# A change to a kernel

A Trainium2 kernel in Tile. Each change is traced through the code before it is run; then its result is given, and at the end why.

## The inputs

From the reference program:

~~~python
kernel_name = 'mk_cond_seq_d1_seqx_r2_3b6518'
_drawn_inputs = setup_inputs
def setup_inputs(seed: int=0):
    np.random.seed(seed)
    _w = jnp.asarray
    def _rec_inputs():
        import jax
        import jax.numpy as jnp
        _rk = jax.random.key(seed)
        x = -0.000125 + 0.9999 * jax.random.normal(jax.random.fold_in(_rk, 1), (4, 1024, 1024), jnp.float32)
        _lenS = 1024 - jax.random.randint(jax.random.fold_in(_rk, 7), (4,), 0, max(1, 1024 // 4) + 1, jnp.int32)
        _lenS2 = 1024 - jax.random.randint(jax.random.fold_in(_rk, 8), (4,), 0, max(1, 1024 // 4) + 1, jnp.int32)
        cond_2048 = 0.00782532 + 1.00527 * jax.random.normal(jax.random.fold_in(_rk, 11), (4, 1024), jnp.float32)
        return (x, cond_2048)
    x, cond_2048 = _rec_inputs()
    def _L0_cond_setup():
        import jax, jax.numpy as jnp
        import numpy as np
        B, T, LATENT, FFN, TEMB = (4, 2048, 128, 512, 1024)
        D = 8 * LATENT
        LN_EPS = 1e-05
        def _layernorm(h, g, b):
            mu = jnp.mean(h, axis=-1, keepdims=True)
            var = jnp.mean(jnp.square(h - mu), axis=-1, keepdims=True)
            return (h - mu) * jax.lax.rsqrt(var + LN_EPS) * g + b
        key = jax.random.key(seed)
        ks = jax.random.split(key, 12)
        s1 = 1.0 / np.sqrt(LATENT)
        s2 = 1.0 / np.sqrt(FFN)
        sd = 1.0 / np.sqrt(D)
        st = 1.0 / np.sqrt(TEMB)
        return {'x': jax.random.normal(ks[0], (B, T, D), dtype=jnp.float32), 'emb': jax.random.normal(ks[1], (B, TEMB), dtype=jnp.float32), 'W1': jax.random.uniform(ks[2], (8, LATENT, FFN), jnp.float32, -s1, s1), 'b1': jax.random.uniform(ks[3], (8, FFN), jnp.float32, -s1, s1), 'W2': jax.random.uniform(ks[4], (8, FFN, LATENT), jnp.float32, -s2, s2), 'b2': jax.random.uniform(ks[5], (8, LATENT), jnp.float32, -s2, s2), 'emb_W': jax.random.uniform(ks[6], (TEMB, 2 * D), jnp.float32, -st, st), 'emb_b': jax.random.uniform(ks[7], (2 * D,), jnp.float32, -st, st), 'ln_g': jnp.ones((D,), jnp.float32), 'ln_b': jnp.zeros((D,), jnp.float32), 'out_W': jax.random.uniform(ks[8], (D, D), jnp.float32, -sd, sd), 'out_b': jax.random.uniform(ks[9], (D,), jnp.float32, -sd, sd)}
    _L0_cond_all = _L0_cond_setup()
    _L0_cond_in = {k: v for k, v in _L0_cond_all.items() if k in ('W1', 'b1', 'W2', 'b2', 'emb_W', 'emb_b', 'ln_g', 'ln_b', 'out_W', 'out_b')}
    del _L0_cond_all
    return {'x': x, 'cond_2048': cond_2048, 'L0_cond_W1': _L0_cond_in['W1'], 'L0_cond_b1': _L0_cond_in['b1'], 'L0_cond_W2': _L0_cond_in['W2'], 'L0_cond_b2': _L0_cond_in['b2'], 'L0_cond_emb_W': _L0_cond_in['emb_W'], 'L0_cond_emb_b': _L0_cond_in['emb_b'], 'L0_cond_ln_g': _L0_cond_in['ln_g'], 'L0_cond_ln_b': _L0_cond_in['ln_b'], 'L0_cond_out_W': _L0_cond_in['out_W'], 'L0_cond_out_b': _L0_cond_in['out_b']}
def setup_inputs(seed=0):
    import zlib
    import numpy as np
    out = dict(_drawn_inputs(seed))
    spreads = {'L0_cond_ln_g': (1.0, 0.2), 'L0_cond_ln_b': (0.0, 0.1)}
    factors = {'L0_cond_emb_b': 6.371, 'L0_cond_out_b': 3.407}
    for name, (base, spread) in spreads.items():
        noise = np.random.default_rng([zlib.crc32(name.encode()), seed]).standard_normal(out[name].shape)
        drawn = base * np.exp(spread * noise) if base else spread * noise
        out[name] = jnp.asarray(drawn.astype(out[name].dtype))
    for name, factor in factors.items():
        out[name] = (out[name] * factor).astype(out[name].dtype)
    return out
~~~

## The kernel

This version passes the check below.

~~~python
from contextlib import ExitStack
import numpy as np
import concourse.bass as bass
import concourse.tile as tile
from concourse import mybir
from concourse._compat import with_exitstack
from concourse.masks import make_identity
F32 = mybir.dt.float32
FR = mybir.dt.float32r
AF = mybir.ActivationFunctionType
ALU = mybir.AluOpType
P = 128
T = 512
NT = 8
NE = 8
NF = 4
LAG = 3
C_B1, C_B2, C_G, C_LB, C_EB, C_OB, C_CO, C_END = 0, 32, 40, 48, 56, 72, 80, 112
@with_exitstack
def fused_kernel(ctx: ExitStack, tc: tile.TileContext, xT, w12, embw, outw, prm, out):
    nc = tc.nc
    PS = bass.MemoryType.PSUM
    wp = ctx.enter_context(tc.tile_pool(name="wp", bufs=1))
    sb = ctx.enter_context(tc.tile_pool(name="sb", bufs=2))
    p1 = ctx.enter_context(tc.tile_pool(name="p1", bufs=3, space=PS))
    p2 = ctx.enter_context(tc.tile_pool(name="p2", bufs=2, space=PS))
    po = ctx.enter_context(tc.tile_pool(name="po", bufs=2, space=PS))
    pq = ctx.enter_context(tc.tile_pool(name="pq", bufs=1, space=PS))
    par = wp.tile([P, C_END], F32, name="par")
    nc.sync.dma_start(out=par, in_=prm)
    eps = wp.tile([P, 1], F32, name="eps")
    nc.vector.memset(eps, 1e-5)
    onef = wp.tile([P, P], F32, name="onef")
    nc.vector.memset(onef, 1.0 / 1024.0)
    ones = wp.tile([P, P], FR, name="ones")
    nc.vector.tensor_copy(ones, onef)
    w1h, w1l, w2h, w2l = [], [], [], []
    owh, owl = [], []
    def split(hi, lo, src, eng_hi, eng_lo):
        if eng_hi is nc.scalar:
            nc.scalar.copy(hi, src)
        else:
            eng_hi.tensor_copy(hi, src)
        eng_lo.tensor_tensor(lo, src, hi.bitcast(F32), ALU.subtract)
    def load_w(e):
        for i, (hs, ls, nm) in enumerate(((w1h, w1l, "w1"), (w2h, w2l, "w2"))):
            raw = sb.tile([P, 512], F32, tag="hi", bufs=8, name=f"raw_{nm}_{e}")
            nc.sync.dma_start(out=raw, in_=w12[e, :, i * 512 : (i + 1) * 512])
            h = wp.tile([P, 512], FR, tag=f"{nm}h{e}", name=f"{nm}h_{e}")
            l = wp.tile([P, 512], FR, tag=f"{nm}l{e}", name=f"{nm}l_{e}")
            split(h, l, raw, nc.vector, nc.vector if e == 0 else nc.gpsimd)
            hs.append(h)
            ls.append(l)
    def load_ow(n):
        h = wp.tile([P, 1024], FR, tag="ow", bufs=16, name=f"owh_{n}")
        l = wp.tile([P, 1024], FR, tag="ow", bufs=16, name=f"owl_{n}")
        for i in range(2):
            raw = sb.tile([P, 512], F32, tag="hi", bufs=8, name=f"raw_ow_{n}_{i}")
            nc.sync.dma_start(out=raw, in_=outw[n, :, i * 512 : (i + 1) * 512])
            c = slice(i * 512, (i + 1) * 512)
            split(h[:, c], l[:, c], raw, nc.vector, nc.gpsimd)
        owh.append(h)
        owl.append(l)
    xcs = {}
    xq = {}
    def load_x(i):
        t, e = divmod(i, NE)
        xc = sb.tile([P, T], F32, tag="xc", bufs=2, name=f"xc_{i}")
        nc.sync.dma_start(out=xc, in_=xT[t, e])
        xcs[i] = xc
    def split_x(i):
        xc = xcs.pop(i)
        xh = sb.tile([P, T], FR, tag="xh", bufs=2, name=f"xh_{i}")
        xl = sb.tile([P, T], FR, tag="xl", bufs=2, name=f"xl_{i}")
        split(xh, xl, xc, nc.scalar, nc.vector)
        xq[i] = (xh, xl)
    def prefetch(i):
        if i + 2 < NT * NE:
            load_x(i + 2)
        if i + 1 < NT * NE:
            split_x(i + 1)
    sc = wp.tile([P, 8, 4], F32, name="sc")
    emb_ps = {}
    def emb_begin():
        nc.scalar.activation(sc.rearrange("p a b -> p (a b)"), par[:, C_CO:C_END], AF.Silu)
        emb_ps[0] = pq.tile([P, 512], F32, tag="q", name="emb_ps")
    def emb_step(kc):
        ps = emb_ps[0]
        ews = []
        for hf in range(2):
            ew = wp.tile([P, 1024], F32, tag="ow", bufs=16, name=f"ew_{kc}_{hf}")
            nc.sync.dma_start(out=ew, in_=embw[kc, :, hf * 1024 : (hf + 1) * 1024])
            ews.append(ew)
        for j in range(4):
            nc.tensor.matmul(
                ps[32 * j : 32 * j + 4, :],
                sc[:, kc, :],
                ews[j // 2][:, (j % 2) * 512 : (j % 2) * 512 + 512],
                start=(kc == 0),
                stop=(kc == 7),
                tile_position=(0, 32 * j),
                skip_group_check=True,
            )
    AB = wp.tile([P, 2, 8, 4], F32, name="AB")
    def emb_end():
        ident = sb.tile([P, P], F32, tag="g", name="ident")
        make_identity(nc, ident)
        eo = sb.tile([P, 512], F32, tag="g", name="eo")
        nc.vector.memset(eo, 0.0)
        ps = emb_ps.pop(0)
        for j in range(4):
            nc.vector.tensor_copy(eo[32 * j : 32 * j + 4, :], ps[32 * j : 32 * j + 4, :])
        tp = pq.tile([P, 512], F32, tag="q", name="emb_tp")
        for c in range(4):
            nc.tensor.transpose(tp[:, c * 128 : (c + 1) * 128], eo[:, c * 128 : (c + 1) * 128], ident)
        ss = sb.tile([P, 2, 8, 4], F32, tag="ss", bufs=1, name="ss")
        for k in range(2):
            for j in range(2):
                jj = 2 * k + j
                src = tp.rearrange("p (c q) -> p c q", c=4)[:, :, 32 * jj : 32 * jj + 4]
                nc.vector.tensor_tensor(
                    ss[:, k, 4 * j : 4 * j + 4, :],
                    src,
                    par[:, C_EB + 8 * k + 4 * j : C_EB + 8 * k + 4 * j + 4].unsqueeze(2).to_broadcast([P, 4, 4]),
                    ALU.add,
                )
        s1 = sb.tile([P, 8, 4], F32, tag="s1", bufs=1, name="s1")
        nc.vector.tensor_scalar(s1, ss[:, 0], 1.0, None, ALU.add)
        nc.vector.tensor_tensor(
            AB[:, 0], s1, par[:, C_G : C_G + 8].unsqueeze(2).to_broadcast([P, 8, 4]), ALU.mult
        )
        tmp = sb.tile([P, 8, 4], F32, tag="s2", bufs=1, name="tmpab")
        nc.vector.tensor_tensor(
            tmp, s1, par[:, C_LB : C_LB + 8].unsqueeze(2).to_broadcast([P, 8, 4]), ALU.mult
        )
        nc.vector.tensor_tensor(AB[:, 1], tmp, ss[:, 1], ALU.add)
    ys = {}
    accs = {}
    def ffn(t, hook):
        y = []
        ys[t] = y
        q = []
        cur = {}
        def second(e, fc, hh, hl):
            if fc == 0:
                cur["ps"] = p2.tile([P, T], F32, tag="f2", name=f"f2_{t}_{e}")
            ps = cur["ps"]
            c = slice(fc * P, (fc + 1) * P)
            nc.tensor.matmul(ps, w2h[e][:, c], hh, start=(fc == 0), stop=False)
            nc.tensor.matmul(ps, w2l[e][:, c], hh, start=False, stop=False)
            nc.tensor.matmul(ps, w2h[e][:, c], hl, start=False, stop=(fc == NF - 1))
            if fc == NF - 1:
                y.append(sb.tile([P, T], F32, tag="y", bufs=18, name=f"y_{t}_{e}"))
                nc.scalar.activation(y[e], ps, AF.Identity, bias=par[:, C_B2 + e : C_B2 + e + 1])
                if e == 1:
                    a = sb.tile([P, T], F32, tag="acc", bufs=1, name=f"acc_{t}")
                    accs[t] = a
                    nc.gpsimd.tensor_tensor(a, y[0], y[1], ALU.add)
                elif e > 1:
                    eng = nc.gpsimd if e < NE - 1 else nc.vector
                    eng.tensor_tensor(accs[t], accs[t], y[e], ALU.add)
        for e in range(NE):
            i = t * NE + e
            prefetch(i)
            xh, xl = xq.pop(i)
            for fc in range(NF):
                ps = p1.tile([P, T], F32, tag="f1", name=f"f1_{i}_{fc}")
                c = slice(fc * P, (fc + 1) * P)
                nc.tensor.matmul(ps, w1h[e][:, c], xh, start=True, stop=False)
                nc.tensor.matmul(ps, w1l[e][:, c], xh, start=False, stop=False)
                nc.tensor.matmul(ps, w1h[e][:, c], xl, start=False, stop=True)
                g = sb.tile([P, T], F32, tag="g", name=f"g_{i}_{fc}")
                nc.scalar.activation(g, ps, AF.Gelu, bias=par[:, C_B1 + e * NF + fc : C_B1 + e * NF + fc + 1])
                hh = sb.tile([P, T], FR, tag="hh", bufs=4, name=f"hh_{i}_{fc}")
                hl = sb.tile([P, T], FR, tag="hl", bufs=4, name=f"hl_{i}_{fc}")
                split(hh, hl, g, nc.scalar if fc % 4 == 3 else nc.vector, nc.vector)
                q.append((e, fc, hh, hl))
                if len(q) > LAG:
                    second(*q.pop(0))
            hook(e)
        while q:
            second(*q.pop(0))
    his = {}
    def split_s(t, d):
        s = ys[t][d]
        h = sb.tile([P, T], FR, tag="hi", bufs=8, name=f"hi_{t}_{d}")
        lo = sb.tile([P, T], FR, tag="y", bufs=18, name=f"lo_{t}_{d}")
        split(h, lo, s, nc.vector, nc.vector)
        his[(t, d)] = (h, lo)
    def stat(t, src, nm):
        sh = sb.tile([P, T], FR, tag="hh", bufs=4, name=f"sh_{nm}_{t}")
        sl = sb.tile([P, T], FR, tag="hl", bufs=4, name=f"sl_{nm}_{t}")
        split(sh, sl, src, nc.vector, nc.vector)
        ps = pq.tile([P, T], F32, tag="q", name=f"q_{nm}_{t}")
        nc.tensor.matmul(ps, ones, sh, start=True, stop=False)
        nc.tensor.matmul(ps, ones, sl, start=False, stop=True)
        return ps
    def ln_a(t):
        y = ys[t]
        mu = stat(t, accs.pop(t), "m")
        acc = sb.tile([P, T], F32, tag="acc", bufs=1, name=f"accv_{t}")
        accs[t] = acc
        for e in range(NE):
            nc.vector.tensor_tensor(y[e], y[e], mu, ALU.subtract)
            if e == 0:
                nc.scalar.activation(acc, y[e], AF.Square)
            else:
                sq = sb.tile([P, T], F32, tag="g", name=f"sq_{t}_{e}")
                nc.scalar.activation(sq, y[e], AF.Square)
                nc.vector.tensor_tensor(acc, acc, sq, ALU.add)
    def ln_b(t):
        y = ys[t]
        b = t // 2
        var = stat(t, accs.pop(t), "v")
        sd = sb.tile([P, T], F32, tag="g", name=f"sd_{t}")
        nc.scalar.activation(sd, var, AF.Sqrt, bias=eps)
        r = sb.tile([P, T], F32, tag="acc", bufs=1, name=f"r_{t}")
        nc.vector.reciprocal(r, sd)
        for e in range(NE):
            nc.vector.tensor_tensor(y[e], y[e], r, ALU.mult)
            nc.scalar.activation(
                y[e],
                y[e],
                AF.Silu,
                bias=AB[:, 1, e, b : b + 1],
                scale=AB[:, 0, e, b : b + 1],
            )
    def out_blk(t, n):
        xr = sb.tile([P, T], F32, tag="xr", bufs=3, name=f"xr_{t}_{n}")
        nc.sync.dma_start(out=xr, in_=xT[t, n])
        ps = po.tile([P, T], F32, tag="o", name=f"o_{t}_{n}")
        for d in range(NE):
            c = slice(d * P, (d + 1) * P)
            hi, lo = his[(t, d)]
            nc.tensor.matmul(ps, owh[n][:, c], hi, start=(d == 0), stop=False)
            nc.tensor.matmul(ps, owl[n][:, c], hi, start=False, stop=False)
            nc.tensor.matmul(ps, owh[n][:, c], lo, start=False, stop=(d == NE - 1))
        nc.vector.scalar_tensor_tensor(
            xr, ps, par[:, C_OB + n : C_OB + n + 1], xr, ALU.add, ALU.add
        )
        nc.sync.dma_start(out=out[t, n], in_=xr)
    load_x(0)
    load_w(0)
    load_x(1)
    split_x(0)
    emb_begin()
    def hook0(e):
        if e + 1 < NE:
            load_w(e + 1)
        emb_step(e)
    def hook1(e):
        if e == 0:
            emb_end()
            ln_a(0)
        if e == 1:
            ln_b(0)
        load_ow(e)
        if e == NE - 1:
            for d in range(NE):
                split_s(0, d)
    for t in range(NT):
        if t == 0:
            ffn(0, hook0)
            continue
        if t == 1:
            ffn(1, hook1)
        else:
            ffn(t, lambda e: split_s(t - 1, e))
        out_blk(t - 1, 0)
        ln_a(t)
        for n in (1, 2, 3):
            out_blk(t - 1, n)
        ln_b(t)
        for n in (4, 5, 6, 7):
            out_blk(t - 1, n)
    for d in range(NE):
        split_s(NT - 1, d)
    for n in range(NE):
        out_blk(NT - 1, n)
def kernel(**inputs):
    import concourse.bacc as bacc
    from concourse.bass_utils import run_bass_kernel_spmd
    a = {k: np.asarray(v) for k, v in inputs.items()}
    x = a["x"].reshape(NT, T, NE, P)
    xT = np.ascontiguousarray(x.transpose(0, 2, 3, 1))
    w1 = a["L0_cond_W1"]
    w2 = a["L0_cond_W2"].reshape(NE, NF, P, P).transpose(0, 2, 1, 3).reshape(NE, P, 512)
    w12 = np.ascontiguousarray(np.concatenate([w1, w2], axis=2))
    embw = np.ascontiguousarray(a["L0_cond_emb_W"].reshape(8, P, 2048))
    outw = np.ascontiguousarray(
        a["L0_cond_out_W"].reshape(NE, P, NE, P).transpose(2, 1, 0, 3).reshape(NE, P, 1024)
    )
    col = lambda v: np.asarray(v).reshape(-1, P).T
    prm = np.ascontiguousarray(
        np.concatenate(
            [
                col(a["L0_cond_b1"]),
                col(a["L0_cond_b2"]),
                col(a["L0_cond_ln_g"]),
                col(a["L0_cond_ln_b"]),
                col(a["L0_cond_emb_b"]),
                col(a["L0_cond_out_b"]),
                a["cond_2048"].reshape(4, 8, P).transpose(2, 1, 0).reshape(P, 32),
            ],
            axis=1,
        )
    )
    arrays = {"xT": xT, "w12": w12, "embw": embw, "outw": outw, "prm": prm}
    nc = bacc.Bacc("TRN2", target_bir_lowering=False, num_devices=1, dynamic_dma_scratch_size=512)
    args = [
        nc.dram_tensor(k, v.shape, mybir.dt.from_np(v.dtype), kind="ExternalInput").ap() for k, v in arrays.items()
    ]
    o = nc.dram_tensor("out_0_dram", (NT, NE, P, T), F32, kind="ExternalOutput").ap()
    with tile.TileContext(nc) as tc:
        fused_kernel(tc, *args, o)
    r = run_bass_kernel_spmd(nc, [arrays], core_ids=[0])
    got = np.asarray(r.results[0]["out_0_dram"])
    return np.ascontiguousarray(got.transpose(0, 3, 1, 2).reshape(4, 1024, 1024))
~~~

## The check

Each version is built for the chip and then run in the instruction-level simulator with its race detector on. The run must end, and the outputs must be finite and agree with the reference within bounds. A version can fail by a data race, a semaphore race, a deadlock, NaN or inf, wrong values, a read of memory that it has not written, or a refusal by the build. The simulator fills memory that was never written with NaN and refuses most reads of bytes that still belong to an earlier tile. Tile gives a tile its slot at its first write; tiles of one tag take their slots in the order in which the code first writes them, while other ready work may be reordered; a deadlock over slots is found when the kernel is built.

## Change 1, to the kernel above

~~~diff
--- before.py
+++ after.py
@@ -27,13 +27,15 @@
     po = ctx.enter_context(tc.tile_pool(name="po", bufs=2, space=PS))
     pq = ctx.enter_context(tc.tile_pool(name="pq", bufs=1, space=PS))
     par = wp.tile([P, C_END], F32, name="par")
-    nc.sync.dma_start(out=par, in_=prm)
     eps = wp.tile([P, 1], F32, name="eps")
     nc.vector.memset(eps, 1e-5)
     onef = wp.tile([P, P], F32, name="onef")
     nc.vector.memset(onef, 1.0 / 1024.0)
     ones = wp.tile([P, P], FR, name="ones")
     nc.vector.tensor_copy(ones, onef)
+    HH_ACT = (3,)
+    SHI_ENG = nc.vector
+    ACC_ENG = lambda e: nc.gpsimd if e < NE - 1 else nc.vector
     w1h, w1l, w2h, w2l = [], [], [], []
     owh, owl = [], []
     def split(hi, lo, src, eng_hi, eng_lo):
@@ -102,15 +104,18 @@
                 skip_group_check=True,
             )
     AB = wp.tile([P, 2, 8, 4], F32, name="AB")
-    def emb_end():
-        ident = sb.tile([P, P], F32, tag="g", name="ident")
+    def emb_out():
+        ident = sb.tile([P, P], F32, tag="xr", bufs=3, name="ident")
         make_identity(nc, ident)
-        eo = sb.tile([P, 512], F32, tag="g", name="eo")
+        eo = sb.tile([P, 512], F32, tag="xr", bufs=3, name="eo")
         nc.vector.memset(eo, 0.0)
         ps = emb_ps.pop(0)
         for j in range(4):
             nc.vector.tensor_copy(eo[32 * j : 32 * j + 4, :], ps[32 * j : 32 * j + 4, :])
-        tp = pq.tile([P, 512], F32, tag="q", name="emb_tp")
+        emb_ps[1] = (ident, eo)
+    def emb_tr():
+        ident, eo = emb_ps.pop(1)
+        tp = po.tile([P, 512], F32, tag="o", name="emb_tp")
         for c in range(4):
             nc.tensor.transpose(tp[:, c * 128 : (c + 1) * 128], eo[:, c * 128 : (c + 1) * 128], ident)
         ss = sb.tile([P, 2, 8, 4], F32, tag="ss", bufs=1, name="ss")
@@ -136,96 +141,88 @@
         nc.vector.tensor_tensor(AB[:, 1], tmp, ss[:, 1], ALU.add)
     ys = {}
     accs = {}
-    def ffn(t, hook):
-        y = []
-        ys[t] = y
-        q = []
-        cur = {}
-        def second(e, fc, hh, hl):
-            if fc == 0:
-                cur["ps"] = p2.tile([P, T], F32, tag="f2", name=f"f2_{t}_{e}")
-            ps = cur["ps"]
-            c = slice(fc * P, (fc + 1) * P)
-            nc.tensor.matmul(ps, w2h[e][:, c], hh, start=(fc == 0), stop=False)
-            nc.tensor.matmul(ps, w2l[e][:, c], hh, start=False, stop=False)
-            nc.tensor.matmul(ps, w2h[e][:, c], hl, start=False, stop=(fc == NF - 1))
-            if fc == NF - 1:
-                y.append(sb.tile([P, T], F32, tag="y", bufs=18, name=f"y_{t}_{e}"))
-                nc.scalar.activation(y[e], ps, AF.Identity, bias=par[:, C_B2 + e : C_B2 + e + 1])
-                if e == 1:
-                    a = sb.tile([P, T], F32, tag="acc", bufs=1, name=f"acc_{t}")
-                    accs[t] = a
-                    nc.gpsimd.tensor_tensor(a, y[0], y[1], ALU.add)
-                elif e > 1:
-                    eng = nc.gpsimd if e < NE - 1 else nc.vector
-                    eng.tensor_tensor(accs[t], accs[t], y[e], ALU.add)
-        for e in range(NE):
-            i = t * NE + e
-            prefetch(i)
-            xh, xl = xq.pop(i)
-            for fc in range(NF):
-                ps = p1.tile([P, T], F32, tag="f1", name=f"f1_{i}_{fc}")
-                c = slice(fc * P, (fc + 1) * P)
-                nc.tensor.matmul(ps, w1h[e][:, c], xh, start=True, stop=False)
-                nc.tensor.matmul(ps, w1l[e][:, c], xh, start=False, stop=False)
-                nc.tensor.matmul(ps, w1h[e][:, c], xl, start=False, stop=True)
-                g = sb.tile([P, T], F32, tag="g", name=f"g_{i}_{fc}")
-                nc.scalar.activation(g, ps, AF.Gelu, bias=par[:, C_B1 + e * NF + fc : C_B1 + e * NF + fc + 1])
-                hh = sb.tile([P, T], FR, tag="hh", bufs=4, name=f"hh_{i}_{fc}")
-                hl = sb.tile([P, T], FR, tag="hl", bufs=4, name=f"hl_{i}_{fc}")
-                split(hh, hl, g, nc.scalar if fc % 4 == 3 else nc.vector, nc.vector)
-                q.append((e, fc, hh, hl))
-                if len(q) > LAG:
-                    second(*q.pop(0))
-            hook(e)
-        while q:
-            second(*q.pop(0))
     his = {}
+    fq = {}
+    def f1(t, i):
+        e, fc = divmod(i, NF)
+        k = t * NE + e
+        if fc == 0:
+            prefetch(k)
+        xh, xl = xq[k] if fc < NF - 1 else xq.pop(k)
+        ps = p1.tile([P, T], F32, tag="f1", name=f"f1_{t}_{i}")
+        c = slice(fc * P, (fc + 1) * P)
+        nc.tensor.matmul(ps, w1h[e][:, c], xh, start=True, stop=False)
+        nc.tensor.matmul(ps, w1l[e][:, c], xh, start=False, stop=False)
+        nc.tensor.matmul(ps, w1h[e][:, c], xl, start=False, stop=True)
+        g = sb.tile([P, T], F32, tag="g", name=f"g_{t}_{i}")
+        nc.scalar.activation(g, ps, AF.Gelu, bias=par[:, C_B1 + i : C_B1 + i + 1])
+        hh = sb.tile([P, T], FR, tag="hh", bufs=4, name=f"hh_{t}_{i}")
+        hl = sb.tile([P, T], FR, tag="hl", bufs=4, name=f"hl_{t}_{i}")
+        split(hh, hl, g, nc.scalar if fc in HH_ACT else nc.vector, nc.vector)
+        fq[(t, i)] = (hh, hl)
+    f2ps = {}
+    def f2(t, i):
+        e, fc = divmod(i, NF)
+        hh, hl = fq.pop((t, i))
+        if fc == 0:
+            f2ps[t] = p2.tile([P, T], F32, tag="f2", name=f"f2_{t}_{e}")
+        ps = f2ps[t]
+        c = slice(fc * P, (fc + 1) * P)
+        nc.tensor.matmul(ps, w2h[e][:, c], hh, start=(fc == 0), stop=False)
+        nc.tensor.matmul(ps, w2l[e][:, c], hh, start=False, stop=False)
+        nc.tensor.matmul(ps, w2h[e][:, c], hl, start=False, stop=(fc == NF - 1))
+        if fc == NF - 1:
+            y = sb.tile([P, T], F32, tag="y", bufs=18, name=f"y_{t}_{e}")
+            ys[(t, e)] = y
+            nc.scalar.activation(y, ps, AF.Identity, bias=par[:, C_B2 + e : C_B2 + e + 1])
+            if e == 1:
+                accs[t] = sb.tile([P, T], F32, tag="acc", bufs=1, name=f"acc_{t}")
+                ACC_ENG(e).tensor_tensor(accs[t], ys[(t, 0)], y, ALU.add)
+            elif e > 1:
+                ACC_ENG(e).tensor_tensor(accs[t], accs[t], y, ALU.add)
     def split_s(t, d):
-        s = ys[t][d]
+        s = ys[(t, d)]
         h = sb.tile([P, T], FR, tag="hi", bufs=8, name=f"hi_{t}_{d}")
         lo = sb.tile([P, T], FR, tag="y", bufs=18, name=f"lo_{t}_{d}")
-        split(h, lo, s, nc.vector, nc.vector)
+        split(h, lo, s, nc.vector if t == 0 else SHI_ENG, nc.vector)
         his[(t, d)] = (h, lo)
-    def stat(t, src, nm):
+    def stat_split(t, nm):
+        src = accs.pop(t)
         sh = sb.tile([P, T], FR, tag="hh", bufs=4, name=f"sh_{nm}_{t}")
         sl = sb.tile([P, T], FR, tag="hl", bufs=4, name=f"sl_{nm}_{t}")
         split(sh, sl, src, nc.vector, nc.vector)
+        return sh, sl
+    def stat_mm(t, nm, hl):
         ps = pq.tile([P, T], F32, tag="q", name=f"q_{nm}_{t}")
-        nc.tensor.matmul(ps, ones, sh, start=True, stop=False)
-        nc.tensor.matmul(ps, ones, sl, start=False, stop=True)
+        nc.tensor.matmul(ps, ones, hl[0], start=True, stop=False)
+        nc.tensor.matmul(ps, ones, hl[1], start=False, stop=True)
         return ps
-    def ln_a(t):
-        y = ys[t]
-        mu = stat(t, accs.pop(t), "m")
-        acc = sb.tile([P, T], F32, tag="acc", bufs=1, name=f"accv_{t}")
-        accs[t] = acc
-        for e in range(NE):
-            nc.vector.tensor_tensor(y[e], y[e], mu, ALU.subtract)
-            if e == 0:
-                nc.scalar.activation(acc, y[e], AF.Square)
-            else:
-                sq = sb.tile([P, T], F32, tag="g", name=f"sq_{t}_{e}")
-                nc.scalar.activation(sq, y[e], AF.Square)
-                nc.vector.tensor_tensor(acc, acc, sq, ALU.add)
-    def ln_b(t):
-        y = ys[t]
-        b = t // 2
-        var = stat(t, accs.pop(t), "v")
+    def ln_center(t, mu, e):
+        y = ys[(t, e)]
+        if e == 0:
+            accs[t] = sb.tile([P, T], F32, tag="acc", bufs=1, name=f"accv_{t}")
+        acc = accs[t]
+        nc.vector.tensor_tensor(y, y, mu, ALU.subtract)
+        if e == 0:
+            nc.scalar.activation(acc, y, AF.Square)
+        else:
+            sq = sb.tile([P, T], F32, tag="g", name=f"sq_{t}_{e}")
+            nc.scalar.activation(sq, y, AF.Square)
+            nc.vector.tensor_tensor(acc, acc, sq, ALU.add)
+    def ln_rstd(t, var):
         sd = sb.tile([P, T], F32, tag="g", name=f"sd_{t}")
         nc.scalar.activation(sd, var, AF.Sqrt, bias=eps)
         r = sb.tile([P, T], F32, tag="acc", bufs=1, name=f"r_{t}")
         nc.vector.reciprocal(r, sd)
-        for e in range(NE):
-            nc.vector.tensor_tensor(y[e], y[e], r, ALU.mult)
-            nc.scalar.activation(
-                y[e],
-                y[e],
-                AF.Silu,
-                bias=AB[:, 1, e, b : b + 1],
-                scale=AB[:, 0, e, b : b + 1],
-            )
-    def out_blk(t, n):
+        return r
+    def ln_norm(t, r, e):
+        y = ys[(t, e)]
+        nc.vector.tensor_tensor(y, y, r, ALU.mult)
+    def ln_silu(t, e):
+        y = ys[(t, e)]
+        b = t // 2
+        nc.scalar.activation(y, y, AF.Silu, bias=AB[:, 1, e, b : b + 1], scale=AB[:, 0, e, b : b + 1])
+    def out_blk(t, n, cb):
         xr = sb.tile([P, T], F32, tag="xr", bufs=3, name=f"xr_{t}_{n}")
         nc.sync.dma_start(out=xr, in_=xT[t, n])
         ps = po.tile([P, T], F32, tag="o", name=f"o_{t}_{n}")
@@ -235,48 +232,90 @@
             nc.tensor.matmul(ps, owh[n][:, c], hi, start=(d == 0), stop=False)
             nc.tensor.matmul(ps, owl[n][:, c], hi, start=False, stop=False)
             nc.tensor.matmul(ps, owh[n][:, c], lo, start=False, stop=(d == NE - 1))
-        nc.vector.scalar_tensor_tensor(
-            xr, ps, par[:, C_OB + n : C_OB + n + 1], xr, ALU.add, ALU.add
-        )
-        nc.sync.dma_start(out=out[t, n], in_=xr)
+            if d == NE - 1:
+                nc.vector.scalar_tensor_tensor(
+                    xr, ps, par[:, C_OB + n : C_OB + n + 1], xr, ALU.add, ALU.add
+                )
+                nc.sync.dma_start(out=out[t, n], in_=xr)
+            cb(n, d)
     load_x(0)
     load_w(0)
+    nc.sync.dma_start(out=par, in_=prm)
     load_x(1)
     split_x(0)
     emb_begin()
-    def hook0(e):
-        if e + 1 < NE:
+    NI = NE * NF
+    for i in range(NI):
+        e, fc = divmod(i, NF)
+        if fc == 0 and e + 1 < NE:
             load_w(e + 1)
-        emb_step(e)
-    def hook1(e):
-        if e == 0:
-            emb_end()
-            ln_a(0)
-        if e == 1:
-            ln_b(0)
-        load_ow(e)
-        if e == NE - 1:
-            for d in range(NE):
-                split_s(0, d)
-    for t in range(NT):
-        if t == 0:
-            ffn(0, hook0)
-            continue
-        if t == 1:
-            ffn(1, hook1)
+        f1(0, i)
+        if i >= LAG:
+            f2(0, i - LAG)
+        if fc == 2:
+            emb_step(e)
+    st = {}
+    for i in range(NI):
+        e, fc = divmod(i, NF)
+        f1(1, i)
+        if i < LAG:
+            f2(0, NI - LAG + i)
         else:
-            ffn(t, lambda e: split_s(t - 1, e))
-        out_blk(t - 1, 0)
-        ln_a(t)
-        for n in (1, 2, 3):
-            out_blk(t - 1, n)
-        ln_b(t)
-        for n in (4, 5, 6, 7):
-            out_blk(t - 1, n)
+            f2(1, i - LAG)
+        if i == 1:
+            emb_out()
+        if i == 3:
+            st["m"] = stat_split(0, "m")
+        if i == 5:
+            emb_tr()
+            st["mu"] = stat_mm(0, "m", st["m"])
+        if fc == 0:
+            load_ow(e)
+        if 6 <= i < 14:
+            ln_center(0, st["mu"], i - 6)
+        if i == 14:
+            st["v"] = stat_split(0, "v")
+        if i == 16:
+            st["r"] = ln_rstd(0, stat_mm(0, "v", st["v"]))
+        if 20 <= i < 28:
+            ln_norm(0, st["r"], i - 20)
+    for d in range(NE):
+        ln_silu(0, d)
+        split_s(0, d)
+    for t in range(2, NT + 1):
+        st = {}
+        def cb(n, d):
+            j = n * NE + d
+            if t > NT:
+                return
+            if j in (1, 3, 5):
+                f2(t - 1, NI - LAG + j // 2)
+            if j == 5:
+                st["m"] = stat_split(t - 1, "m")
+            if j == 11:
+                st["mu"] = stat_mm(t - 1, "m", st["m"])
+                for e in range(NE):
+                    ln_center(t - 1, st["mu"], e)
+                st["v"] = stat_split(t - 1, "v")
+            if j == 32:
+                st["r"] = ln_rstd(t - 1, stat_mm(t - 1, "v", st["v"]))
+                for e in range(NE):
+                    ln_norm(t - 1, st["r"], e)
+                    ln_silu(t - 1, e)
+            if j >= 57 and j % 2 == 1 and j < 63 and t < NT:
+                f1(t, (j - 57) // 2)
+        for n in range(NE):
+            out_blk(t - 2, n, cb)
+        if t < NT:
+            for i in range(LAG, NI):
+                f1(t, i)
+                f2(t, i - LAG)
+                if i % 4 == 3:
+                    split_s(t - 1, i // 4)
     for d in range(NE):
         split_s(NT - 1, d)
     for n in range(NE):
-        out_blk(NT - 1, n)
+        out_blk(NT - 1, n, lambda n, d: None)
 def kernel(**inputs):
     import concourse.bacc as bacc
     from concourse.bass_utils import run_bass_kernel_spmd
~~~

### Trace

1. The hunks, in order.
 - The `par` DMA moves from the top to after `load_w(0)`; `HH_ACT`, `SHI_ENG` and `ACC_ENG` are defined.
 - `emb_end` becomes `emb_out` (`ident`, `eo` now in tag `xr`, 3 slots) and `emb_tr` (`emb_tp` now in `po`, tag `o`).
 - `ffn` becomes `f1` and `f2`, keyed by tile and block index; `ys` is keyed by `(t, e)`. Tags `f1`, `f2`, `g`, `hh`, `hl`, `y` (18) and `acc` (1) are used.
 - `stat` becomes `stat_split` and `stat_mm`; `ln_a` and `ln_b` become `ln_center`, `ln_rstd`, `ln_norm` and `ln_silu`. Tags `acc`, `g`, `hh`, `hl`, `q`.
 - `out_blk` takes a callback `cb(n, d)`.
 - The drivers are rewritten: loops for t=0 and t=1 over 32 blocks, then an out-block loop for t=2..8 with interleaved work.

2. Moved `par` load. Is any column of `par` read before it is written? The first reader is `emb_begin()`, reading `par[:, C_CO:C_END]`, and the DMA is issued three calls earlier. `f1` biases come later still. `C_B1 + i` with i = 4e+fc equals the old `C_B1 + e * NF + fc`. This closes.

3. PSUM space: 3 + 2 + 2 + 1 = 8 banks, one [128, 512] F32 tile each, so 2 KiB per slot. `emb_tp` in tag `o` has that same shape. The four transposes each start at a 128-column offset in one bank and nothing accumulates, so clearing of written-bits between them is harmless; the Trainium skill's PSUM page says the clear touches bits and not data. SBUF tags keep their counts, and `xr` tiles stay at most 512 columns.

4. Embedding. `emb_step(e)` runs at fc == 2 for e = 0..7, all in the t=0 loop. `emb_out` at i=1 of t=1 reads `emb_ps[0]` and stores `emb_ps[1]`; `emb_tr` at i=5 pops it. `ident`, `eo` take two of three `xr` slots, released by the transposes before the first `xr_0_n`. `AB` is written at i=5 and read first in `ln_silu(0, d)` after the loop. `emb_ps` holds the one `q` slot until `emb_out`; `q_m_0` comes at i=5. `load_ow(0)` at i=0 needs `ow` slots held by `ew` tiles, all of whose readers are already written. This closes.

5. Tag `hh`, 4 slots, t=0. At i=3, blocks 0..3 are live and `f2(0, 0)` releases one; at i=4 the new tile takes it. At i=31, `f2(0, 28)` runs. In t=1, i=0,1,2 run `f2(0, 29)`, `30`, `31`; i=3 runs `f2(1, 0)`.

6. Does the delayed statistic choke `hh`? At i=3, after `f2(1, 0)`, blocks 1, 2, 3 are live and `sh_m_0` fills the fourth slot. At i=4, `hh_1_4` needs a slot; `f2(1, 1)`, written after it, frees one and needs only `hh_1_1` and `hl_1_1`, already made. At i=5, `hh_1_5` waits in the same way on `f2(1, 2)`, then `stat_mm` frees `sh_m_0`. No edge returns to the waiting copy, so there is no cycle here.

7. Tag `acc`, 1 slot. The first writes in code order must be listed.
 - `acc_0`: `f2(0, 7)`, at i=10 of t=0. Last reader: `stat_split(0, "m")` at i=3 of t=1.
 - `accv_0`: `ln_center(0, mu, 0)` at i=6 of t=1. Last reader: `stat_split(0, "v")` at i=14.
 - `acc_1`: `f2(1, i - LAG)` with `e == 1`, fc = 3 is block 7, so i=10 of t=1.
 - `r_0`: `ln_rstd` at i=16 of t=1.
 So `acc_1` stands between `accv_0` and `r_0`.

8. Can `acc_1` wait for `accv_0`? `if 6 <= i < 14: ln_center(0, st["mu"], i - 6)` and the split at i=14 need `y_0_e`, `mu` and `g`, `hh` and `hl` slots, not `acc_1`. GpSimd's accumulate is held until then, but the scheduler may place other ready work. That wait alone ends.

9. Can `r_0` then get the slot? It needs `acc_1` released. `accs[1]` is accumulated in by every `f2(1, ...)` with e = 2..7 and fc = 3, and its last reader is `stat_split(t - 1, "m")` under `if j == 5` of t=2. The final accumulate is in `f2(1, 31)`, called as `f2(t - 1, NI - LAG + j // 2)` at j=5, which first writes `y_1_7`.

10. Does `y_1_7` depend on `r_0`? The last call of the t=1 loop is `f2(1, 28)`, so y tiles written by then are `y_0_0..7` and `y_1_0..6`, 15 of 18 slots. Next in code order come the eight `lo_0_d` tiles of `split_s(0, d)`, also tag `y`, and only then `y_1_7`. First writes of one tag keep code order, so `y_1_7` follows `lo_0_0` through `lo_0_7`. The slots also fall short: `lo_0_0..2` bring the count to 18, and `lo_0_3` needs `y_0_0` released, whose last reader is `split_s(0, 0)`.

11. What does `lo_0_0` need? `split_s(0, 0)` reads `y_0_0` after `ln_silu(0, 0)`, after `ln_norm(0, st["r"], 0)` with `nc.vector.tensor_tensor(y, y, r, ALU.mult)`. That reads `r_0`.

12. The chain closes on itself: `r_0` waits for the `acc` slot of `acc_1`; `acc_1` is released by `stat_split(1, "m")`, which needs the add of `y_1_7`; `y_1_7` is first written after `lo_0_d`; `lo_0_d` needs y values scaled by `r_0`. No choice among ready instructions breaks it, since each edge is a data edge or a same-tag order.

13. Was this cycle in the earlier version? There `hook1` ran `ln_b(0)` at the end of e=1, after eight blocks of which `second` had consumed five (0..4). Block 7, which creates `acc_1`, came later. The order was `accv_0`, `r_0`, `acc_1`, so `r_0` never stood behind `acc_1`. The shift of `ln_rstd` to i=16 is what swaps them.

14. Steady phase, t=2 onward. `acc_t` is first written in `f2(t, 7)` after the whole out-block loop, while `r_{t-1}` is made and used at j=32. The order `acc`, `accv`, `r` holds. `f1(t, 0..2)` come at j = 57, 59, 61 and the tail starts at `LAG`; `f2(t, 29..31)` come at j = 1, 3, 5 of the next trip. `xq.pop(k)` occurs at fc = 3. At t = NT+0 = 8 the callback still does the statistics of tile 7 and skips `f1`. `range(2, NT + 1)` covers out blocks 0..6 and the final loop covers 7. No other fault appears.

15. Forecast. The fault met first is the slot cycle over the single `acc` slot and tag `y` in the t=1 phase. It is certain under the same-tag ordering and found when the kernel is built, ahead of any numeric result. A deadlock is expected.

Verdict before the run: it deadlocks (chance of passing: 3 in 100).

### Result

The version deadlocked.

~~~text
DeadlockException: Deadlock detected!
Tile xr_0_3_1578 (needed by I-1579, InstDMACopy from kernel.py::227) is waiting for a slot of tag 'xr' of pool 'sb' (bufs=3); all of that tag's slots are held by xr_0_0_1437, xr_0_1_1482, xr_0_2_1549.
Tile r_0_1128 (needed by I-1129, InstReciprocal from kernel.py::216) is waiting for a slot of tag 'acc' of pool 'sb' (bufs=1); all of that tag's slots are held by acc_1_986.
Tile xh_18_1802 (needed by I-1804, InstTensorCopy from kernel.py::43) is waiting for a slot of tag 'xh' of pool 'sb' (bufs=2); all of that tag's slots are held by xh_16_1327, xh_17_1728.
Tile xc_20_1865 (needed by I-1866, InstDMACopy from kernel.py::71) is waiting for a slot of tag 'xc' of pool 'sb' (bufs=2); all of that tag's slots are held by xc_18_1726, xc_19_1800.
Tile f1_2_3_1782 (needed by I-1783, InstMatmult from kernel.py::154) is waiting for a slot of tag 'f1' of pool 'p1' (bufs=3); all of that tag's slots are held by f1_2_0_1732, f1_2_1_1748, f1_2_2_1764.
If the tiles on a line above must be live at the same time, raise bufs= for their tag or give some of them another tag.
  line 353, in kernel: with tile.TileContext(nc) as tc:
~~~

## Trying a fix

Step 12 found this cycle: `r_0_1128`, needed by I-1129, waits for the single `acc` slot held by `acc_1_986`. The `r` tile needs a slot outside `acc`; tag `xr` has three slots of its size, and no `xr` tile's release before `r_0` depends on `acc_1`.

~~~diff
--- before.py
+++ after.py
@@ -213,5 +213,5 @@
         sd = sb.tile([P, T], F32, tag="g", name=f"sd_{t}")
         nc.scalar.activation(sd, var, AF.Sqrt, bias=eps)
-        r = sb.tile([P, T], F32, tag="acc", bufs=1, name=f"r_{t}")
+        r = sb.tile([P, T], F32, tag="xr", bufs=3, name=f"r_{t}")
         nc.vector.reciprocal(r, sd)
         return r
~~~

`r_0` follows `ident` and `eo` into the third `xr` slot, so `acc_1` no longer blocks it. Later `r` comes after `xr` of block 4 and waits for block 2's output DMA, which needs nothing from `r`. SBUF does not grow, whereas another 2 KiB `acc` slot would overrun the roughly 1 KiB left. Tag `y` then stays within its 18 slots while `lo_0_d` replaces `y_0_d`. The main risk is a second slot cycle hidden in the new interleaving. Chance of passing: 88 in 100.

The patched version passed the check.

The pass confirms that taking `r` out of tag `acc` removes the deadlock and that no second slot cycle was behind it; the patched version was not run on a chip. The patch cures the fault for the check. It applies to every tile, although the reported cycle needed it only for tile 0, and gives up one of three `xr` slots to `r` while it lives. The SBUF estimate for a second `acc` slot was not tested.

## Why change 1 failed

A single-slot tag is safe when no tile in its first-write order must wait for a holder whose release depends on that tile. This follows from the stated rule that tiles of one tag are first written in code order. Before the change, `ln_b(0)` ran inside `hook1` at e == 1, so `r_0` came ahead of `acc_1`. The patched version leaves `acc`, `accv`, `acc` of the next tile, with no `r` behind them.

On a chip. The build stops while the instructions are being ordered, so no program exists and nothing reaches a chip.

The trace in hindsight. The forecast of a deadlock was right. Steps 7 to 12 decided it, and step 13 explains why the earlier kernel was free of it. The message confirms the `acc` edge; the `y` edge rests on the code and on same-tag order, since no `y` tile is listed as waiting. The patched version passes with the `y` order untouched, which fits: breaking the `acc` edge is enough. The pass also agrees with step 14, that the steady phase holds no other fault, for the check; with `r` in tag `xr`, it does not test that step's order of `acc`, `accv` and `r` in one slot.

To carry over. When software pipelining moves a statistic later, list the first writes of each single-slot tag in the new code order, and check that no tile of the next iteration comes between two tiles of the current one while its release depends on the later one.
